# A change to a kernel

A Trainium2 kernel in raw Bass. Each change is traced through the code before it is run; then its result is given, and at the end why.

## The inputs

From the reference program:

~~~python
kernel_name = 'mk_gnn_preln_d4_gnn_r32_7aa908'
~~~

The reference program's inputs, by name, type and shape:

~~~text
x: float32 [1024, 128]
src: int32 [16384]
dst: int32 [16384]
edge_weight: float32 [16384]
L0_gnn_Wm1: float32 [256, 256]
L0_gnn_bm1: float32 [256]
L0_gnn_Wm2: float32 [256, 256]
L0_gnn_bm2: float32 [256]
L0_gnn_Wn1: float32 [512, 512]
L0_gnn_bn1: float32 [512]
L0_gnn_Wn2: float32 [512, 128]
L0_gnn_bn2: float32 [128]
L1_gnn_W0: float32 [128, 128]
L1_gnn_a_src0: float32 [4, 32]
L1_gnn_a_dst0: float32 [4, 32]
L1_gnn_b0: float32 [128]
L1_gnn_W1: float32 [128, 128]
L1_gnn_a_src1: float32 [4, 32]
L1_gnn_a_dst1: float32 [4, 32]
L1_gnn_b1: float32 [128]
L1_gnn_W2: float32 [128, 128]
L1_gnn_a_src2: float32 [4, 32]
L1_gnn_a_dst2: float32 [4, 32]
L1_gnn_b2: float32 [128]
L1_gnn_ln0_g: float32 [128]
L1_gnn_ln0_b: float32 [128]
L1_gnn_ln1_g: float32 [128]
L1_gnn_ln1_b: float32 [128]
L2_gnn_W: float32 [128, 128]
L2_gnn_b: float32 [128]
L3_gnn_W1: float32 [128, 128]
L3_gnn_b1: float32 [128]
L3_gnn_W2: float32 [128, 128]
L3_gnn_b2: float32 [128]
~~~

## The kernel

This version passes the check below. Parts that the changes do not touch are left out, as marked.

~~~python
from contextlib import ExitStack
import concourse.bass as bass
from concourse import mybir
from concourse.alu_op_type import AluOpType as ALU
P = 128
N, E, D = 1024, 16384, 128
NB = N // P
T = E // P
F2 = 2 * D
PAIR = 2 * P
NPAIR = E // PAIR + NB
NCH = 2 * NPAIR
NASK = NPAIR + 2
HEADS, C = 4, 32
CAP = 10
LN_EPS = 1e-5
SLOPE = 0.2
FRAC = 1.0 / 1024.0
FAR = -1e30
BANK = 512
fp32, bf16, fp16 = mybir.dt.float32, mybir.dt.bfloat16, mybir.dt.float16
i32, u32, i16 = mybir.dt.int32, mybir.dt.uint32, mybir.dt.int16
# ... lines 23 to 26 left out
        self.eng, self.sem, self.count, self.base = eng, sem, 0, 0
# ... lines 28 to 31 left out
def gnn_kernel(nc, I, out):
    ctx = ExitStack()
    with ctx:
        sems = {}
        def S(name):
            if name not in sems:
                sems[name] = ctx.enter_context(nc.semaphore(name))
            return sems[name]
        def sb(name, shape, dt=fp32):
            return ctx.enter_context(nc.sbuf_tensor(name, shape, dt))
        PS = ctx.enter_context(nc.psum_tensor("PS", [P, 8 * BANK], fp32))
        def bank(k, n=1):
# ... lines 44 to 50 stand in the diff
        notbefb = sb("notbefb", [P, P], bf16)
        ones = sb("ones", [P, P])
        onesb = sb("onesb", [P, P], bf16)
        x = sb("x", [P, NB, D])
        srci = sb("srci", [P, T], i32)
# ... lines 56 to 63 stand in the diff
        bm2r = sb("bm2r", [1, F2])
        h = sb("h", [P, NB, D + 1])
        hn = sb("hn", [P, NB, D])
        hnT = sb("hnT", [P, N])
        ssq = sb("ssq", [P, NB])
        nrm = sb("nrm", [P, NB])
        Ur = sb("Ur", [P, NB, D + 1])
        hT = sb("hT", [P, N])
        bst = sb("bst", [P, NB, 6])
        bmv = sb("bmv", [P, NB, 2])
        ve = sb("ve", [P, NB])
        sd = sb("sd", [P, NB])
        rstd = sb("rstd", [P, NB])
        rt = sb("rt", [P, NB])
        BT = sb("BT", [P, NB, N])
        bflat = BT[:].rearrange("p b n -> p (b n)")
        PQ = bflat[:, NB * N // 2:NB * N].rearrange("p (b t f) -> p b t f", b=NB, t=2)
# ... lines 81 to 89 stand in the diff
        pb = sb("pb", [P, NB])
        off = sb("off", [P, NB])
        pos = sb("pos", [P, T])
        posi = sb("posi", [P, T], i32)
        loi = sb("loi", [P, T], i32)
# ... lines 95 to 103 stand in the diff
        sew0 = sb("sew0", [P, NCH])
        sewv = sb("sewv", [P, NCH])
        sewb = sb("sewb", [P, NCH], bf16)
        ssrc = sb("ssrc", [P, NCH], i32)
# ... lines 108 to 110 left out
        srcl = sb("srcl", [P, NCH])
        dstf = sb("dstf", [P, NCH])
        valid = sb("valid", [P, NCH])
        rngp = sb("rngp", [P, 2, NCH])
        rngm = sb("rngm", [P, 2, NCH])
        rngf = sb("rngf", [P, 2, NPAIR])
        rngi = sb("rngi", [P, NPAIR], i32)
# ... lines 118 to 148 stand in the diff
        Acols = sb("Acols", [P, 3, 2 * HEADS])
# ... lines 150 to 176 stand in the diff
        b31 = sb("b31", [P, 1])
        b32 = sb("b32", [P, D])
        HP = msum[:].rearrange("p i n -> p (i n)").bitcast(bf16)[:, 0:3 * NB * (D + 1)]\
# ... lines 180 to 182 left out
        zT = TT[0]
        block = ctx.enter_context(nc.Block())
        @block.sync
        def _(eng):
            eng.dma_start(x[:], I["x"].rearrange("(b p) f -> p b f", p=P)).then_inc(S("x_loaded"), 16)
            eng.dma_start(srci[:], I["src"].rearrange("(p t) -> p t", t=T)).then_inc(S("edges_loaded"), 16)
            eng.dma_start(dsti[:], I["dst"].rearrange("(p t) -> p t", t=T)).then_inc(S("edges_loaded"), 16)
            eng.dma_start(ew, I["edge_weight"].rearrange("(p t) -> p t", t=T)).then_inc(S("edges_loaded"), 16)
            eng.dma_start(Wm1[:], I["L0_gnn_Wm1"].rearrange("(k p) n -> p k n", p=P)).then_inc(S("wm_loaded"), 16)
            eng.dma_start(Wm2[:], I["L0_gnn_Wm2"].rearrange("(k p) n -> p k n", p=P)).then_inc(S("wm_loaded"), 16)
            eng.dma_start(bm1[:], I["L0_gnn_bm1"].partition_broadcast(P)).then_inc(S("wm_loaded"), 16)
            eng.dma_start(bm2[:], I["L0_gnn_bm2"].rearrange("(a n) -> a n", a=1)).then_inc(S("wm_loaded"), 16)
            for l in range(3):
                eng.dma_start(Wg[:, l, :], I[f"L1_gnn_W{l}"]).then_inc(S("wg_loaded"), 16)
                for i, a in enumerate(("src", "dst")):
                    eng.dma_start(acol[:, l, i:i + 1], I[f"L1_gnn_a_{a}{l}"].rearrange("h (c o) -> (h c) o", o=1))\
# ... lines 199 to 206 stand in the diff
            eng.dma_start(Qtab.rearrange("(b p) f -> p b f", p=P), PQ[:, :, 1, :]).then_inc(S("tables_stored"), 16)
            eng.wait_ge(S("tables_stored"), 32)
            eng.dma_start(Wn2[:], I["L0_gnn_Wn2"].rearrange("(k p) n -> p k n", p=P)).then_inc(S("wn_loaded"), 16)
            for k in range(4):
                eng.dma_start(bn1[:, k:k + 1], I["L0_gnn_bn1"][k * P:(k + 1) * P].rearrange("(p o) -> p o", o=1))\
                   .then_inc(S("wn_loaded"), 16)
            eng.dma_start(bn2[:], I["L0_gnn_bn2"].partition_broadcast(P)).then_inc(S("wn_loaded"), 16)
            eng.dma_start(b2[:], I["L2_gnn_b"].partition_broadcast(P)).then_inc(S("w3_loaded"), 16)
            eng.dma_start(W3[:, 0, :], I["L3_gnn_W1"]).then_inc(S("w3_loaded"), 16)
            eng.dma_start(W3[:, 1, :], I["L3_gnn_W2"]).then_inc(S("w3_loaded"), 16)
            eng.dma_start(b31[:], I["L3_gnn_b1"].rearrange("(p o) -> p o", o=1)).then_inc(S("w3_loaded"), 16)
            eng.dma_start(b32[:], I["L3_gnn_b2"].partition_broadcast(P)).then_inc(S("w3_loaded"), 16)
            eng.wait_ge(S("gathers_over"), 1)
            eng.wait_ge(S("kept_out"), NB)
            eng.dma_start(Wn1, I["L0_gnn_Wn1"].rearrange("(k p) n -> p k n", p=P)).then_inc(S("wn_loaded"), 16)
# ... lines 222 to 225 left out
        def _(eng):
# ... lines 227 to 255 left out
            g.partition_all_reduce(rngm[:].rearrange("p a c -> p (a c)"), rngp[:].rearrange("p a c -> p (a c)"),
                                   P, bass.bass_isa.ReduceOp.max).then_inc(S("spans_reduced"), 1)
# ... lines 258 to 265 left out
                eng.wait_ge(S("slot0_landed"), 64 * i + 64)
                g.sem_inc(S("gathered"), 1)
            eng.wait_ge(S("slot1_landed"), 64 * rounds)
# ... lines 269 to 274 stand in the diff
            def layernorm(k):
                eng.wait_ge(S(f"{k}_var"), 1)
                a.activation(sd[:], ve[:], ACT.Sqrt).then_inc(S(f"{k}_sd"), 1)
            layernorm("ln0")
# ... lines 279 to 284 left out
            a.activation(hT[:], bank(0, 2), ACT.Copy).then_inc(S("ln0_hT"), 1)
# ... lines 286 to 290 left out
            for b in range(NB):
                a.activation(hn[:, b, :], h[:, b, 0:D], ACT.Copy, scale=nrm[:, b:b + 1]).then_inc(S("hn_ready"), 1)
            eng.wait_ge(S("hn_Tp"), 1)
            a.activation(hnT[:], bank(0, 2), ACT.Copy).then_inc(S("hnT_ready"), 1)
            for b in range(NB):
                eng.wait_ge(S("sim_done"), b + 1)
                a.activation(Esim[:, b, :], bank(2 + b % 2), ACT.Exp).then_inc(S("esim_ready"), 1)
            for b in range(NB):
                eng.wait_ge(S("u_done"), b + 1)
                a.activation(Ur[:, b, :], bank(b % 2)[:, 0:D + 1], ACT.Copy).then_inc(S("u_ready"), 1)
            eng.wait_ge(S("WgT_done"), 1)
            a.activation(WgT[:].rearrange("p l f -> p (l f)"), bank(4), ACT.Copy).then_inc(S("WgT_ready"), 1)
            a.activation(Wx[:, :, 0:D], Wg[:, 0:3, :], ACT.Copy).then_inc(S("Wx_ready"), 1)
# ... lines 304 to 309 left out
            a.activation(m1T[:].rearrange("p k e -> p (k e)"), bank(6), ACT.Relu).then_inc(S("m1_ready"), 1)
            def scaled_onehots(g):
# ... lines 312 to 315 left out
                a.activation(OHs32[:], OHs[:], ACT.Copy).then_inc(S("scaled_ready"), 1)
            with eng.Fori(0, NB) as b:
                g0 = eng.value_load(tabs[0:1, bass.ds(b, 1)], min_val=0, max_val=NPAIR - 2)
                end = eng.value_load(tabs[0:1, bass.ds(b + NB, 1)], min_val=1, max_val=NPAIR - 1)
                with eng.Fori(g0, end) as g:
# ... lines 321 to 324 left out
                    a.activation(m2s[:].rearrange("p k e -> p (k e)"), bank(7), ACT.Relu).then_inc(S("m2_ready"), 1)
                    eng.wait_ge(S("t_done"), g + 2)
                    a.activation(m1T[:].rearrange("p k e -> p (k e)"), bank(6), ACT.Relu).then_inc(S("m1_ready"), 1)
# ... lines 328 to 330 left out
                a.activation(msum[:, :, bass.ds(b * P, P)], bank(4)[:, 0:F2].rearrange("p (f n) -> p f n", f=2),
                             ACT.Copy)\
                    .then_inc(S("msum_out"), 1)
            for b in range(NB):
                eng.wait_ge(S("SKT_done"), b + 1)
                a.activation(SKT[:, :, b * P:(b + 1) * P],
                             bank(6 + b % 2).bitcast(bf16).rearrange("p (j n) -> p j n", j=NB), ACT.Copy,
                             scale=1.0 / FRAC).then_inc(S("SKT_ready"), 1)
# ... lines 339 to 344 stand in the diff
                a.activation(n1T[:, m, half * BANK:(half + 1) * BANK], bank(6 + i % 2), ACT.Relu, bias=bn1[:, m:m + 1])\
                    .then_inc(S("n1_ready"), 1)
# ... lines 347 to 385 stand in the diff
            transposed("ln5")
            eng.wait_ge(S("w3_loaded"), 80)
            for half in range(2):
                eng.wait_ge(S("z_done"), half + 1)
                a.activation(zT[:, half * BANK:(half + 1) * BANK], bank(6 + half), ACT.Relu, bias=b31[:])\
                    .then_inc(S("z_ready"), 1)
        @block.vector
        def _(eng):
            v = nc.vector
            link = Chain(eng, S("vector_chain"))
            def link_all(send):
                for b in range(NB):
                    last = send(b)
                link(last)
            def layernorm(k, src, dst, relu=True):
                link_all(lambda b: v.bn_stats(bst[:, b, :], src[:, b, :]))
                link_all(lambda b: v.bn_aggr(bmv[:, b, :], bst[:, b, :]))
                v.tensor_scalar(ve[:], bmv[:, :, 1], LN_EPS, None, ALU.add).then_inc(S(f"{k}_var"), 1)
                eng.wait_ge(S(f"{k}_sd"), 1)
                link(v.reciprocal(rstd[:], sd[:]))
                link(v.tensor_tensor(rt[:], rstd[:], rstd[:], ALU.mult))
                link(v.tensor_tensor(rt[:], rt[:], ve[:], ALU.mult))
                link(v.tensor_scalar(rt[:], rt[:], -0.5, 1.5, ALU.mult, ALU.add))
                link(v.tensor_tensor(rstd[:], rstd[:], rt[:], ALU.mult))
                link_all(lambda b: v.tensor_scalar(dst[:, b, 0:D], src[:, b, :], bmv[:, b, 0:1], rstd[:, b:b + 1],
# ... lines 411 to 416 stand in the diff
            link(v.memset(bm2p[:], 0.0))
            link(v.memset(h[:, :, D:D + 1], 1.0))
            eng.wait_ge(S("x_loaded"), 16)
            layernorm("ln0", x, h)
# ... lines 421 to 423 left out
            link_all(lambda b: v.tensor_scalar(H[:, b, :], blkf[:], float(b), None, ALU.is_equal))
# ... lines 425 to 434 left out
            v.tensor_copy(identb[:], ident[:]).then_inc(S("consts"), 1)
# ... lines 436 to 449 left out
            v.reciprocal(nrm[:], nrm[:]).then_inc(S("norms_inverted"), 1)
            eng.wait_ge(S("wg_loaded"), 16 * 17)
# ... lines 452 to 483 left out
            for t in range(T):
                u = t % RING
                if t >= RING:
                    eng.wait_ge(S("sort_free"), t - RING + 1)
# ... lines 488 to 491 left out
            eng.wait_ge(S("sort_free"), T)
# ... lines 493 to 495 left out
            v.tensor_scalar(sdst, paired(skey), N - 1, None, ALU.bitwise_and).then_inc(S("indices_ready"), 1)
            v.tensor_scalar(gsrc, paired(ssrc), 0, None, ALU.max).then_inc(S("indices_ready"), 1)
            v.tensor_copy(sewv[:], bank(5)[:, NCH:2 * NCH]).then_inc(S("sort_read"), 1)
# ... lines 499 to 505 left out
            v.tensor_tensor(rngp[:, 0, :], sew0[:], valid[:], ALU.mult).then_inc(S("spans_masked"), 1)
# ... lines 507 to 523 left out
            v.tensor_tensor(MS[:], G[:, 0, 0, :, :], G[:, 0, 1, :, :], ALU.add).then_inc(S("msg_ready"), 1)
# ... lines 525 to 550 left out
            v.tensor_tensor(MS[:], G[:, 1, 0, :, :], G[:, 1, 1, :, :], ALU.add).then_inc(S("msg_ready"), 1)
            with eng.Fori(0, NB) as b:
                g0 = eng.value_load(tabs[0:1, bass.ds(b, 1)], min_val=0, max_val=NPAIR - 2)
                end = eng.value_load(tabs[0:1, bass.ds(b + NB, 1)], min_val=1, max_val=NPAIR - 1)
                with eng.Fori(g0, end) as g:
# ... lines 556 to 571 left out
                    for k in range(2):
                        last = v.tensor_scalar(OHs[:, k, :], iotaN[:, 0:P], srcl[:, bass.ds(2 * g + 2 + k, 1)], None,
                                               ALU.is_equal)
                    last.then_inc(S("src_onehots"), 1)
                    eng.wait_ge(S("counts_added"), g + 2)
# ... lines 577 to 588 stand in the diff
            link(v.tensor_scalar(rden[:], rden[:], -1.0, None, ALU.mult))
            eng.wait_ge(S("SKT_done"), 1)
# ... lines 591 to 596 stand in the diff
            every = lambda ap: ap.unsqueeze(1).to_broadcast([P, NB, D])
            nodes = lambda k: bank(k, 2).rearrange("p (b f) -> p b f", f=D)
# ... lines 599 to 667 stand in the diff
                link(v.tensor_copy(HP[:, k, :, :], h[:] if k == 0 else Ur[:]))
                if k < 2:
                    link(v.tensor_tensor(Ur[:], h[:] if k == 0 else Ur[:], HP[:, k, :, :], ALU.subtract))
            v.tensor_copy(rank[:], rden[:, 0:2]).then_inc(S("HP_ready"), 1)
            eng.wait_ge(S("mean_done"), 1)
            link_all(lambda b: v.tensor_copy(cnt[:, b:b + 1],
                                             bank(4 + b // 3)[:, b % 3 * EXT + D:b % 3 * EXT + D + 1]))
            link(v.tensor_scalar(none[:], cnt[:], 1.0, -1.0, ALU.min, ALU.mult))
# ... lines 676 to 691 left out
            v.tensor_tensor(hT[:], hT[:], bank(4, 2), ALU.add).then_inc(S("wsum_ready"), 1)
# ... lines 693 to 696 left out
        def _(eng):
            t = nc.tensor
            def transpose_nodes(src, banks):
                for b in range(NB):
                    last = t.transpose(PS[:, banks * BANK + b * P:banks * BANK + (b + 1) * P], src[:, b, 0:D], ident[:])
                return last
# ... lines 703 to 705 left out
            t.matmul(bank(6)[:, NB:2 * NB], ones[:], tot[:], start=True, stop=True).then_inc(S("prefixed"), 1)
# ... lines 707 to 710 left out
            for b in range(NB):
                if b >= 2:
                    eng.wait_ge(S("PQ_ready"), b - 1)
                to = bank(2 + b % 2)
                t.matmul(to[:, 0:F2], hT[:, b * P:(b + 1) * P], Wm1[:, 0, :], start=True, stop=True)
                t.matmul(to[:, F2:2 * F2], hT[:, b * P:(b + 1) * P], Wm1[:, 1, :], start=True, stop=False)
                t.matmul(to[:, F2:2 * F2], ones[0:1, :], bm1[0:1, :], start=False, stop=True).then_inc(S("PQ_done"), 1)
# ... lines 718 to 723 left out
            def matched(b):
# ... lines 725 to 727 left out
                for i, m in enumerate(others):
                    col = b % (NB // 2) * P
# ... lines 730 to 732 left out
            for i in range(T):
                eng.wait_ge(S("sort_onehots"), i + 1)
                t.matmul(bank(5)[:, 0:2 * NCH], OHlo[:, i % RING, :], KV[:, i % RING, :, :].rearrange("p k c -> p (k c)"),
                         start=(i == 0), stop=(i == T - 1)).then_inc(S("sort_free"), 1)
# ... lines 737 to 748 left out
                if i == 96:
                    eng.wait_ge(S("wg_loaded"), 16 * 17)
# ... lines 751 to 772 left out
            def second_layer(k):
                to = bank(7)[:, k * F2:(k + 1) * F2]
# ... lines 775 to 789 left out
            with eng.Fori(0, NB) as b:
# ... lines 791 to 825 left out
                eng.wait_ge(S("counts_out"), b + 1)
# ... lines 827 to 843 left out
            for i in range(8):
                m, half = divmod(i, 2)
                if i >= 2:
                    eng.wait_ge(S("n1_ready"), i - 1)
                for c in range(4):
                    src = hT[:] if c == 0 else catT[c - 1]
                    last = t.matmul(bank(6 + i % 2), Wn1[:, c, m * P:(m + 1) * P], src[:, half * BANK:(half + 1) * BANK],
# ... lines 851 to 853 left out
            for b in range(NB):
                for m in range(4):
# ... lines 856 to 933 stand in the diff
                    for k in range(3):
                        w = D + 1 if k == 0 else D
                        last = t.matmul(bank(4 + b // 3)[:, b % 3 * EXT:b % 3 * EXT + w],
# ... lines 937 to 940 left out
            transpose_nodes(Y, 0).then_inc(S("agg_Tp"), 1)
# ... lines 942 to 982 left out
~~~

## The check

Each version is built for the chip and then run in the instruction-level simulator with its race detector on. The run must end, and the outputs must be finite and agree with the reference within bounds. A version can fail by a data race, a semaphore race, a deadlock, NaN or inf, wrong values, a read of memory that it has not written, or a refusal by the build. The simulator fills memory that was never written with NaN and refuses most reads of bytes that still belong to an earlier tile. The race detector takes semaphore waits and drains, with what follows from them, as order. Queue order serves between TensorE's matmuls and transposes, except in the row-tile case below; on another engine it does not order a compute instruction's write after an earlier compute instruction's read, whatever the distance. It also counts as data races, when nothing orders them, two engines on one PSUM bank and 32-partition quadrant, reads included; two matmuls from different row tiles of one tiling mode into one bank and quadrant; and two Pool instructions in which different Q7 cores both read or both write the same 16 partitions, the cores being counted from each operand's start partition. A wait on an engine's compute instruction covers its earlier compute instructions. Most reads of SBUF or PSUM bytes last written under another tensor's name are refused, padding included.

## Change 1, to the kernel above

~~~diff
--- before.py
+++ after.py
@@ -44,7 +44,8 @@
             return PS[:, k * BANK:(k + n) * BANK]
         pid = sb("pid", [P, 1])
         iota = sb("iota", [P, NCH])
-        iotaN = sb("iotaN", [P, N], fp16)
+        early = sb("early", [P, 2, 2 * F2])
+        iotaN = early[:, 0, :].bitcast(fp16)
         ident = sb("ident", [P, P])
         before = sb("before", [P, P])
         beforeb = sb("beforeb", [P, P], bf16)
@@ -56,8 +57,8 @@
         dsti = sb("dsti", [P, T], i32)
         carried = sb("carried", [P, 2, T])
         key, ew = carried[:, 0, :], carried[:, 1, :]
-        Wm1 = sb("Wm1", [P, 2, F2])
-        Wm2 = sb("Wm2", [P, 2, F2])
+        Wm = sb("Wm", [P, 2, 2, F2])
+        Wm1, Wm2 = Wm[:, 0, :, :], Wm[:, 1, :, :]
         bm1 = sb("bm1", [P, F2])
         bm2 = sb("bm2", [1, F2])
         bm2p = sb("bm2p", [P, F2], bf16)
@@ -81,9 +82,12 @@
         Esim = bflat[:, 0:NB * N // 2].rearrange("p (b n) -> p b n", b=NB)
         blki = sb("blki", [P, T], i32)
         blkf = sb("blkf", [P, T])
-        H = sb("H", [P, NB, T])
-        cs = sb("cs", [P, NB, T])
-        onesT = sb("onesT", [P, NB * T], bf16)
+        CT = sb("CT", [P, NB, N])
+        cflat = CT[:].rearrange("p b n -> p (b n)")
+        H = cflat[:, 0:N].rearrange("p (b t) -> p b t", b=NB)
+        cs = cflat[:, N:2 * N].rearrange("p (b t) -> p b t", b=NB)
+        onesT = cflat[:, 2 * N:2 * N + N // 2].bitcast(bf16)
+        CThigh = CT[:].bitcast(bf16).rearrange("p b (n t) -> p b n t", t=2)[:, :, :, 1]
         tot = sb("tot", [P, NB])
         npf = sb("npf", [P, NB])
         npi = sb("npi", [P, NB], i32)
@@ -95,9 +99,10 @@
         lo = sb("lo", [P, T])
         hi = sb("hi", [P, T])
         RING = 4
-        m2s = sb("m2s", [P, 2, F2])
+        late = sb("late", [P, 2, 2 * F2])
+        m2s = late[:, 0, :].rearrange("p (k f) -> p k f", k=2)
         OHlo = m2s[:].rearrange("p k f -> p (k f)").rearrange("p (r n) -> p r n", r=RING)
-        KV = sb("KV", [P, RING, 2, NCH])
+        KV = cflat[:, 3 * N:3 * N + RING * 2 * NCH].rearrange("p (r k c) -> p r k c", r=RING, k=2)
         tabs = sb("tabs", [P, 2 * NB + 1], i32)
         skey = sb("skey", [P, NCH], i32)
         sew = sb("sew", [P, 3, NCH])
@@ -118,31 +123,32 @@
         nfrom = sb("nfrom", [P, NPAIR])
         stg = sb("stg", [P, 2, 4], u32)
         G = sb("G", [P, 2, 2, 2, F2])
-        MS = sb("MS", [P, 2, F2])
-        m1T = sb("m1T", [P, 4, P])
-        OHs = sb("OHs", [P, 2, P], bf16)
-        OHs32 = sb("OHs32", [P, 2, P])
+        edge = sb("edge", [P, 2, 2 * F2])
+        MS = edge[:, 0, :].rearrange("p (k f) -> p k f", k=2)
+        m1T = edge[:, 1, :].rearrange("p (k e) -> p k e", k=4)
+        hots = sb("hots", [P, N], bf16)
+        OHs = hots[:, 0:PAIR].rearrange("p (k n) -> p k n", k=2)
+        OHe = hots[:, PAIR:N].rearrange("p (k j n) -> p k j n", k=2, j=3)
+        scratch = sb("scratch", [P, 2, PAIR])
+        OHs32, prod = (scratch[:, i, :].rearrange("p (k n) -> p k n", k=2) for i in range(2))
         OHc = sb("OHc", [P, 2, P], fp16)
-        OHe = sb("OHe", [P, 2, 3, P], bf16)
         OHd = sb("OHd", [P, 2, N + P], bf16)
-        prod = sb("prod", [P, 2, P])
         rank = sb("rank", [P, 2])
         keepv = sb("keepv", [P, 2])
         msum = sb("msum", [P, 2, N])
-        CT = sb("CT", [P, NB, N], i16)
         sqj = sb("sqj", [P, D])
         cntf = sb("cntf", [P, N])
         zeros = hn[:].rearrange("p b f -> p (b f)").bitcast(bf16)
         Ptab = nc.dram_tensor("Ptab", [N, F2], fp32, kind="Internal").ap()
         Qtab = nc.dram_tensor("Qtab", [N, F2], fp32, kind="Internal").ap()
         Wn1 = G[:].rearrange("p s t k f -> p (s t k f)").rearrange("p (k n) -> p k n", k=4)
-        Wn2 = sb("Wn2", [P, 4, D])
+        Wn2 = late[:, 1, :].rearrange("p (k n) -> p k n", k=4)
         bn1 = sb("bn1", [P, 4])
         bn2 = sb("bn2", [P, D])
         catT = [msum[:, 0, :], msum[:, 1, :], hnT[:]]
         n1T = sb("n1T", [P, 4, N])
         SK = n1T[:].rearrange("p m n -> p (m n)").bitcast(bf16).rearrange("p (b n) -> p b n", b=NB)
-        Wg = sb("Wg", [P, 4, D])
+        Wg = early[:, 1, :].rearrange("p (k n) -> p k n", k=4)
         WgT = sb("WgT", [P, 4, D])
         acol = sb("acol", [P, 3, 2])
         headm = sb("headm", [P, HEADS])
@@ -150,27 +156,36 @@
         EXT = D + 2 * HEADS
         Wx = sb("Wx", [P, 3, EXT])
         bg = sb("bg", [P, 3, D])
-        lng = sb("lng", [P, 2, D])
-        lnb = sb("lnb", [P, 2, D])
+        lng = sb("lng", [P, 2])
+        lnb = sb("lnb", [P, 2])
         identb = sb("identb", [P, P], bf16)
         HX = sb("HX", [P, NB, HEADS, C + 1])
         AL = sb("AL", [P, NB, 2 * HEADS])
         Sx = sb("Sx", [P, NB, HEADS])
-        zl = sb("zl", [P, NB, HEADS])
-        lz = sb("lz", [P, NB, HEADS])
         Aall = sb("Aall", [P, NB, HEADS])
-        Ball = sb("Ball", [P, NB, HEADS])
+        nmr = sb("nmr", [P, NB])
+        s2n = sb("s2n", [P, NB, HEADS])
         s8 = sb("s8", [P, NB, HEADS])
         s2 = sb("s2", [P, NB, HEADS])
         rden = sb("rden", [P, NB])
         mask = n1T[:].rearrange("p m n -> p (m n)").bitcast(bf16).rearrange("p (b n) -> p b n", b=NB)
         SKT = sb("SKT", [P, NB, N], bf16)
-        TT = [H[:].rearrange("p b t -> p (b t)"), cs[:].rearrange("p b t -> p (b t)")]
-        Eb = [cntf[:], hnT[:]]
-        EC = [G[:, i, :, :, :].rearrange("p t k f -> p (t k f)") for i in range(2)]
-        Brow = msum
-        junk = [OHd[:, i, 0:N] for i in range(2)]
-        OT = KV[:].rearrange("p r k c -> p (r k c)")[0:C + 1, 0:N]
+        RINGS = 3
+        TT = [early[:].rearrange("p i f -> p (i f)"), late[:].rearrange("p i f -> p (i f)"),
+              Ur[:].rearrange("p b f -> p (b f)")[:, 0:N]]
+        Eb = [cntf[:], hnT[:], Wm[:].rearrange("p w k f -> p (w k f)")]
+        EC = [G[:, i, :, :, :].rearrange("p t k f -> p (t k f)") for i in range(2)]\
+            + [edge[:].rearrange("p i f -> p (i f)")]
+        Crow = msum
+        junk = [hots[:], scratch[:].rearrange("p i f -> p (i f)").bitcast(bf16)]
+        UNITS = HEADS * NB
+        Srow = lambda hd: 0 if hd == 0 else 6
+        Arow = lambda hd: 2 + 2 * (hd % 2)
+        on_dve = lambda n: n >= UNITS - NB and n % 2 == 1
+        POOLED = sum(not on_dve(n) for n in range(UNITS))
+        pooled = lambda n: sum(not on_dve(m) for m in range(n))
+        held = lambda n: n - pooled(n)
+        OT = OHd[:].rearrange("p k n -> p (k n)").bitcast(fp32)[0:C + 1, 0:N]
         Y = hn
         b2 = sb("b2", [P, D])
         W3 = sb("W3", [P, 2, D])
@@ -199,8 +214,10 @@
                        .then_inc(S("wg_loaded"), 16)
                 eng.dma_start(bg[:, l, :], I[f"L1_gnn_b{l}"].partition_broadcast(P)).then_inc(S("wg_loaded"), 16)
             for l in range(2):
-                eng.dma_start(lng[:, l, :], I[f"L1_gnn_ln{l}_g"].partition_broadcast(P)).then_inc(S("wg_loaded"), 16)
-                eng.dma_start(lnb[:, l, :], I[f"L1_gnn_ln{l}_b"].partition_broadcast(P)).then_inc(S("wg_loaded"), 16)
+                eng.dma_start(lng[:, l:l + 1], I[f"L1_gnn_ln{l}_g"].rearrange("(p o) -> p o", o=1))\
+                   .then_inc(S("wg_loaded"), 16)
+                eng.dma_start(lnb[:, l:l + 1], I[f"L1_gnn_ln{l}_b"].rearrange("(p o) -> p o", o=1))\
+                   .then_inc(S("wg_loaded"), 16)
             eng.dma_start(Wg[:, 3, :], I["L2_gnn_W"]).then_inc(S("wg_loaded"), 16)
             eng.wait_ge(S("PQ_ready"), NB)
             eng.dma_start(Ptab.rearrange("(b p) f -> p b f", p=P), PQ[:, :, 0, :]).then_inc(S("tables_stored"), 16)
@@ -269,6 +286,15 @@
             g.sem_inc(S("gathered"), 1)
             eng.wait_ge(S("slot0_landed"), 64 * rounds)
             g.sem_inc(S("gathers_over"), 1)
+            for l in range(3):
+                for n in range(UNITS):
+                    if on_dve(n):
+                        continue
+                    eng.wait_ge(S("gat_exp"), POOLED * l + pooled(n) + 1)
+                    if n >= RINGS:
+                        eng.wait_ge(S("gat_pv"), UNITS * l + n - RINGS + 1)
+                    g.tensor_tensor(EC[n % RINGS], Eb[pooled(n) % RINGS], CT[:, n % NB, :], ALU.mult)\
+                     .then_inc(S("gat_ec"), 1)
         @block.scalar
         def _(eng):
             a = nc.scalar
@@ -339,6 +365,7 @@
             eng.wait_ge(S("catT_done"), 1)
             a.activation(catT[2], bank(4, 2), ACT.Copy).then_inc(S("catT_ready"), 1)
             eng.wait_ge(S("wn_loaded"), 16 * 7)
+            eng.wait_ge(S("loops_added"), 1)
             for i in range(8):
                 m, half = divmod(i, 2)
                 eng.wait_ge(S("n1_done"), i + 1)
@@ -347,39 +374,64 @@
             def transposed(k):
                 eng.wait_ge(S(f"{k}_Tp"), 1)
                 a.activation(hT[:], bank(0, 2), ACT.Copy).then_inc(S(f"{k}_hT"), 1)
+            def to_gat(k, gain, shift):
+                eng.wait_ge(S(f"{k}_scaled"), 1)
+                for b in range(NB // 2, NB):
+                    a.activation(h[:, b, 0:D], (x if k == "ln1" else Y)[:, b, :], ACT.Identity, bias=nmr[:, b:b + 1],
+                                 scale=rstd[:, b:b + 1]).then_inc(S("normed_act"), 1)
+                for half in range(2):
+                    eng.wait_ge(S(f"{k}_Tp"), half + 1)
+                    a.activation(hT[:, half * BANK:(half + 1) * BANK], bank(half), ACT.Relu, bias=shift, scale=gain)\
+                        .then_inc(S(f"{k}_hT"), 1)
             layernorm("ln1")
-            transposed("ln1")
+            to_gat("ln1", 1.0, 0.0)
             for l in range(3):
-                k = f"g{l}"
+                def distances(hd):
+                    eng.wait_ge(S("gat_rowD_done"), HEADS * l + hd + 1)
+                    a.activation(Crow[:, hd % 2, :], bank(Arow(hd), 2), ACT.Copy, scale=SLOPE - 1.0)\
+                        .then_inc(S("gat_rowC"), 1)
+                distances(0)
                 eng.wait_ge(S("gat_ext_done"), l + 1)
                 for i, nb in enumerate((3, 3, 2)):
                     ext = bank(4 + i)[:, 0:nb * EXT].rearrange("p (b c) -> p b c", c=EXT)
+                    a.activation(AL[:, 3 * i:3 * i + nb, :], ext[:, :, D:EXT], ACT.Copy)
                     a.activation(HX[:, 3 * i:3 * i + nb, :, 0:C], ext[:, :, 0:D].rearrange("p b (h c) -> p b h c", c=C),
-                                 ACT.Copy)
-                    a.activation(AL[:, 3 * i:3 * i + nb, :], ext[:, :, D:EXT], ACT.Copy).then_inc(S("gat_ext"), 1)
+                                 ACT.Copy).then_inc(S("gat_ext"), 1)
+                distances(1)
                 def sums_out(hd):
-                    eng.wait_ge(S("gat_pv"), HEADS * NB * l + NB * (hd + 1))
                     if hd:
                         eng.wait_ge(S("sumsT"), HEADS * l + hd)
-                    a.activation(OT, bank(6, 2)[0:C + 1, :], ACT.Copy).then_inc(S("sums"), 1)
-                for hd in range(HEADS):
-                    if hd >= 2:
-                        eng.wait_ge(S("gat_tt"), HEADS * NB * l + NB * (hd - 1))
-                    eng.wait_ge(S("gat_rowB_done"), HEADS * l + hd + 1)
-                    a.activation(Brow[:, hd % 2, :], bank(4, 2), ACT.Copy).then_inc(S("gat_rowB"), 1)
-                    for j in range(NB):
-                        n = NB * hd + j
-                        if hd and j == 1:
-                            sums_out(hd - 1)
-                        eng.wait_ge(S("gat_tt"), HEADS * NB * l + n + 1)
-                        if n >= 2:
-                            eng.wait_ge(S("gat_ec"), HEADS * NB * l + n - 1)
-                        a.activation(Eb[n % 2], TT[n % 2], ACT.Exp, bias=s2[:, j, hd:hd + 1])\
-                            .then_inc(S("gat_exp"), 1)
+                    eng.wait_ge(S("gat_pv_half"), HEADS * l + hd + 1)
+                    a.activation(OT[:, 0:BANK], bank(0)[0:C + 1, :], ACT.Copy).then_inc(S("sums"), 1)
+                    eng.wait_ge(S("gat_pv"), UNITS * l + NB * (hd + 1))
+                    a.activation(OT[:, BANK:N], bank(1)[0:C + 1, :], ACT.Copy).then_inc(S("sums"), 1)
+                def exponentials(n):
+                    eng.wait_ge(S("gat_bounded"), POOLED * l + pooled(n) + 1)
+                    a.activation(Eb[pooled(n) % RINGS], Eb[pooled(n) % RINGS], ACT.Exp, bias=1.0, scale=-1.0)\
+                        .then_inc(S("gat_exp"), 1)
+                for n in range(UNITS):
+                    hd, j = divmod(n, NB)
+                    eng.wait_ge(S("gat_tt"), UNITS * l + n + 1)
+                    if on_dve(n):
+                        if held(n):
+                            eng.wait_ge(S("gat_ec_dve"), (UNITS - POOLED) * l + held(n))
+                        a.activation(bank(6, 2), TT[n % RINGS], ACT.Exp, bias=s2[:, j, hd:hd + 1])\
+                            .then_inc(S("gat_exp_dve"), 1)
+                    else:
+                        if pooled(n) >= RINGS:
+                            eng.wait_ge(S("gat_ec"), POOLED * l + pooled(n) - RINGS + 1)
+                        a.activation(Eb[pooled(n) % RINGS], TT[n % RINGS], ACT.Relu, bias=s2n[:, j, hd:hd + 1], scale=-1.0)\
+                            .then_inc(S("gat_bounded"), 1)
+                    if n and not on_dve(n - 1):
+                        exponentials(n - 1)
+                    if hd and j == 3:
+                        sums_out(hd - 1)
+                    if hd and j == 4 and hd + 1 < HEADS:
+                        distances(hd + 1)
                 sums_out(HEADS - 1)
                 if l < 2:
                     layernorm(f"ln{l + 2}")
-                    transposed(f"ln{l + 2}")
+                    to_gat(f"ln{l + 2}", lng[:, l:l + 1], lnb[:, l:l + 1])
             layernorm("ln4")
             transposed("agg")
             layernorm("ln5")
@@ -411,6 +463,20 @@
                                                    ALU.subtract, ALU.mult))
                 if relu:
                     v.tensor_scalar(dst[:, :, 0:D], dst[:, :, 0:D], 0.0, None, ALU.max).then_inc(S(f"{k}_h"), 1)
+            def to_gat(k, src):
+                link_all(lambda b: v.bn_aggr(bmv[:, b, :], bst[:, b, :]))
+                v.tensor_scalar(ve[:], bmv[:, :, 1], LN_EPS, None, ALU.add).then_inc(S(f"{k}_var"), 1)
+                eng.wait_ge(S(f"{k}_sd"), 1)
+                link(v.reciprocal(rstd[:], sd[:]))
+                link(v.tensor_tensor(rt[:], rstd[:], rstd[:], ALU.mult))
+                link(v.tensor_tensor(rt[:], rt[:], ve[:], ALU.mult))
+                link(v.tensor_scalar(rt[:], rt[:], -0.5, 1.5, ALU.mult, ALU.add))
+                link(v.tensor_tensor(rstd[:], rstd[:], rt[:], ALU.mult))
+                v.scalar_tensor_tensor(nmr[:], bmv[:, :, 0], -1.0, rstd[:], ALU.mult, ALU.mult)\
+                    .then_inc(S(f"{k}_scaled"), 1)
+                for b in range(NB // 2):
+                    v.tensor_scalar(h[:, b, 0:D], src[:, b, :], bmv[:, b, 0:1], rstd[:, b:b + 1],
+                                    ALU.subtract, ALU.mult).then_inc(S("normed_dve"), 1)
             link(v.memset(ones[:], 1.0))
             link(v.memset(onesb[:], 1.0))
             link(v.memset(onesT[:], 1.0))
@@ -577,12 +643,13 @@
                     for k in range(2):
                         v.tensor_scalar(OHd[:, k, 0:N], iotaN[:], dstf[:, bass.ds(2 * g + 2 + k, 1)], None, ALU.is_equal)
                 eng.wait_ge(S("pair_done"), end + 1)
-                v.tensor_copy(cntf[:], bank(0, 2)).then_inc(S("counts_out"), 1)
+                ct = CT[:, bass.ds(b, 1), :].rearrange("p o n -> p (o n)")
+                whole = cntf[:, 0:N // 2].bitcast(i16)
+                v.tensor_scalar(ct, bank(0, 2), 1.0, None, ALU.mult).then_inc(S("counts_out"), 1)
                 eng.wait_ge(S("counts_out"), b + 1)
-                ct = CT[:, bass.ds(b, 1), :].rearrange("p o n -> p (o n)")
-                v.tensor_copy(ct, cntf[:]).then_inc(S("ct_out"), 1)
+                v.tensor_copy(whole, ct).then_inc(S("ct_out"), 1)
                 eng.wait_ge(S("ct_out"), b + 1)
-                v.tensor_tensor(SK[:, bass.ds(b, 1), :].rearrange("p o n -> p (o n)"), cntf[:], ct, ALU.subtract)\
+                v.tensor_tensor(SK[:, bass.ds(b, 1), :].rearrange("p o n -> p (o n)"), ct, whole, ALU.subtract)\
                     .then_inc(S("kept_out"), 1)
                 eng.wait_ge(S("kept_out"), b + 1)
             link(v.reciprocal(rden[:], Ur[:, :, D]))
@@ -591,6 +658,7 @@
             for b in range(NB):
                 v.scalar_tensor_tensor(hn[:, b, :], Ur[:, b, 0:D], rden[:, b:b + 1], h[:, b, 0:D], ALU.mult, ALU.add)\
                     .then_inc(S("u_final"), 1)
+            link_all(lambda b: v.tensor_tensor(CT[:, b, :], CT[:, b, :], SK[:, b, :], ALU.subtract))
             link_all(lambda b: v.tensor_tensor(CT[:, b, b * P:(b + 1) * P], CT[:, b, b * P:(b + 1) * P], ident[:],
                                                ALU.add))
             v.tensor_copy(rank[:], rden[:, 0:2]).then_inc(S("loops_added"), 1)
@@ -599,69 +667,80 @@
             eng.wait_ge(S("n2_done"), 1)
             link(v.tensor_tensor(Ur[:, :, 0:D], nodes(0), every(bn2[:]), ALU.add))
             link(v.scalar_tensor_tensor(x[:], Ur[:, :, 0:D], 0.0, x[:], ALU.max, ALU.add))
-            layernorm("ln1", x, h)
+            link_all(lambda b: v.bn_stats(bst[:, b, :], x[:, b, :]))
+            to_gat("ln1", x)
             for i in range(NB):
                 eng.wait_ge(S("maskT_done"), i + 1)
-                v.tensor_scalar(mask[:, i, :], bank(2 * (i % 2)).bitcast(i16), 0.5, FAR, ALU.is_lt, ALU.mult)\
+                v.tensor_scalar(mask[:, i, :], bank(2 + i % 2).bitcast(i16), 0.5, FAR, ALU.is_lt, ALU.mult)\
                     .then_inc(S("mask_ready"), 1)
             eng.wait_ge(S("mask_ready"), NB)
             for l in range(3):
-                k = f"g{l}"
-                for hd in range(HEADS):
+                def maxima(hd, blocks):
                     eng.wait_ge(S("gat_rowS_done"), HEADS * l + hd + 1)
-                    for i in range(NB):
+                    for i in blocks:
                         n = NB * hd + i
                         if n >= 2:
-                            eng.wait_ge(S("gat_smax"), HEADS * NB * l + n - 1)
-                        v.tensor_tensor_reduce(junk[n % 2], bank(2 * (hd % 2), 2), mask[:, i, :], 1.0, 2 * FAR,
+                            eng.wait_ge(S("gat_smax"), UNITS * l + n - 1)
+                        v.tensor_tensor_reduce(junk[n % 2], bank(Srow(hd), 2), mask[:, i, :], 1.0, 2 * FAR,
                                                ALU.add, ALU.max, Sx[:, i, hd:hd + 1]).then_inc(S("gat_smax"), 1)
-                eng.wait_ge(S("gat_smax"), HEADS * NB * l + NB * HEADS)
+                def columns(hd):
+                    eng.wait_ge(S("gat_smax"), UNITS * l + NB * (hd + 1))
+                    dcol = AL[:, :, HEADS + hd]
+                    d8, below = (bank(Srow(hd))[:, i * NB:(i + 1) * NB] for i in range(2))
+                    link(v.tensor_scalar(d8, dcol, 1.0 - SLOPE, None, ALU.mult))
+                    link(v.scalar_tensor_tensor(below, Sx[:, :, hd], -SLOPE, d8, ALU.mult, ALU.add))
+                    v.scalar_tensor_tensor(Aall[:, :, hd], Sx[:, :, hd], -1.0, below, ALU.mult, ALU.min)                        .then_inc(S("cols_ready"), 1)
+                def divide(hd, half):
+                    o = bank(Arow(hd))[:, 0:NB * (C + 1)].rearrange("p (b c) -> p b c", c=C + 1)[:, half, :]
+                    link(v.reciprocal(rden[:, half], o[:, :, C]))
+                    return v.tensor_tensor(Y[:, half, hd * C:(hd + 1) * C], o[:, :, 0:C],
+                                           rden[:, half].unsqueeze(2).to_broadcast([P, half.stop - half.start, C]),
+                                           ALU.mult)
+                maxima(0, range(NB))
                 eng.wait_ge(S("gat_ext"), 3 * l + 3)
-                dcol = AL[:, :, HEADS:2 * HEADS]
-                link(v.tensor_tensor(zl[:], dcol, Sx[:], ALU.add))
-                link(v.scalar_tensor_tensor(lz[:], zl[:], SLOPE, zl[:], ALU.mult, ALU.max))
-                link(v.tensor_tensor(Aall[:], dcol, lz[:], ALU.subtract))
-                link(v.scalar_tensor_tensor(Ball[:], dcol, SLOPE, lz[:], ALU.mult, ALU.subtract))
                 link(v.tensor_scalar(s8[:], AL[:, :, 0:HEADS], 1.0 - SLOPE, None, ALU.mult))
-                v.tensor_scalar(s2[:], AL[:, :, 0:HEADS], SLOPE, None, ALU.mult).then_inc(S("cols_ready"), 1)
-                eng.wait_ge(S("cols_ready"), l + 1)
-                def weighted(n):
-                    eng.wait_ge(S("gat_exp"), HEADS * NB * l + n + 1)
-                    if n >= 2:
-                        eng.wait_ge(S("gat_pv"), HEADS * NB * l + n - 1)
-                    v.scalar_tensor_tensor(EC[n % 2], Eb[n % 2], 2.0, CT[:, n % NB, :], ALU.min, ALU.mult)\
-                        .then_inc(S("gat_ec"), 1)
-                def divide(hd):
-                    eng.wait_ge(S("sumsT"), HEADS * l + hd + 1)
-                    o = bank(4)[:, 0:NB * (C + 1)].rearrange("p (b c) -> p b c", c=C + 1)
-                    link(v.reciprocal(rden[:], o[:, :, C]))
-                    v.tensor_tensor(Y[:, :, hd * C:(hd + 1) * C], o[:, :, 0:C],
-                                    rden[:].unsqueeze(2).to_broadcast([P, NB, C]), ALU.mult)\
-                        .then_inc(S("head_divided"), 1)
-                    eng.wait_ge(S("head_divided"), HEADS * l + hd + 1)
-                for n in range(NB * HEADS):
+                link(v.tensor_scalar(s2[:], AL[:, :, 0:HEADS], SLOPE, None, ALU.mult))
+                link(v.tensor_scalar(s2n[:], AL[:, :, 0:HEADS], -SLOPE, 1.0, ALU.mult, ALU.add))
+                columns(0)
+                for n in range(UNITS):
                     hd, j = divmod(n, NB)
                     if j == 0:
                         eng.wait_ge(S("gat_rowA_done"), HEADS * l + hd + 1)
-                        eng.wait_ge(S("gat_rowB"), HEADS * l + hd + 1)
-                    if n >= 2:
-                        eng.wait_ge(S("gat_exp"), HEADS * NB * l + n - 1)
-                    v.scalar_tensor_tensor(TT[n % 2], bank(2 * (hd % 2), 2), s8[:, j, hd:hd + 1], Brow[:, hd % 2, :],
-                                           ALU.add, ALU.max).then_inc(S("gat_tt"), 1)
-                    if n:
-                        weighted(n - 1)
-                    if j == 3 and hd:
-                        divide(hd - 1)
-                weighted(NB * HEADS - 1)
-                divide(HEADS - 1)
-                link(v.tensor_tensor(Y[:], Y[:], every(bg[:, l, :]), ALU.add))
+                        eng.wait_ge(S("gat_rowC"), HEADS * l + hd + 1)
+                    if n >= RINGS and on_dve(n - RINGS):
+                        eng.wait_ge(S("gat_exp_dve"), (UNITS - POOLED) * l + held(n - RINGS) + 1)
+                    elif n >= RINGS:
+                        eng.wait_ge(S("gat_bounded"), POOLED * l + pooled(n - RINGS) + 1)
+                    v.scalar_tensor_tensor(TT[n % RINGS], Crow[:, hd % 2, :], s8[:, j, hd:hd + 1], bank(Arow(hd), 2),
+                                           ALU.max, ALU.add).then_inc(S("gat_tt"), 1)
+                    if hd + 1 < HEADS and j < 6:
+                        maxima(hd + 1, ((0,), (1, 2), (3,), (4, 5), (6,), (7,))[j])
+                        if j == 5:
+                            columns(hd + 1)
+                    if on_dve(n - 1):
+                        eng.wait_ge(S("gat_exp_dve"), (UNITS - POOLED) * l + held(n))
+                        eng.wait_ge(S("gat_pv"), UNITS * l + n - RINGS)
+                        v.scalar_tensor_tensor(EC[(n - 1) % RINGS], bank(6, 2), 2.0, CT[:, (n - 1) % NB, :],
+                                               ALU.min, ALU.mult).then_inc(S("gat_ec_dve"), 1)
+                    if hd and j == 3:
+                        eng.wait_ge(S("sumsT"), HEADS * l + hd)
+                        divide(hd - 1, slice(0, NB)).then_inc(S("head_divided"), 1)
+                eng.wait_ge(S("gat_exp_dve"), (UNITS - POOLED) * (l + 1))
+                eng.wait_ge(S("gat_pv"), UNITS * l + UNITS - RINGS)
+                v.scalar_tensor_tensor(EC[(UNITS - 1) % RINGS], bank(6, 2), 2.0, CT[:, NB - 1, :],
+                                       ALU.min, ALU.mult).then_inc(S("gat_ec_dve"), 1)
+                for i in range(2):
+                    half = slice(i * NB // 2, (i + 1) * NB // 2)
+                    eng.wait_ge(S("last_sumsT"), 2 * l + i + 1)
+                    link(divide(HEADS - 1, half))
+                    if l == 2:
+                        link(v.tensor_tensor(x[:, half, :], x[:, half, :], Y[:, half, :], ALU.add))
+                    else:
+                        for b in range(half.start, half.stop):
+                            last = v.bn_stats(bst[:, b, :], Y[:, b, :])
+                        link(last)
                 if l < 2:
-                    layernorm(f"ln{l + 2}", Y, h, relu=False)
-                    hf = h[:, :, 0:D]
-                    link(v.tensor_tensor(hf, hf, every(lng[:, l, :]), ALU.mult))
-                    link(v.tensor_tensor(hf, hf, every(lnb[:, l, :]), ALU.add))
-                    v.tensor_scalar(hf, hf, 0.0, None, ALU.max).then_inc(S(f"ln{l + 2}_h"), 1)
-            link(v.tensor_tensor(x[:], x[:], Y[:], ALU.add))
+                    to_gat(f"ln{l + 2}", Y)
             layernorm("ln4", x, h)
             eng.wait_ge(S("ln4_h"), 1)
             for k in range(3):
@@ -856,78 +935,95 @@
                     last = t.matmul(PS[:, b * P:(b + 1) * P], n1T[:, m, b * P:(b + 1) * P], Wn2[:, m, :],
                                     start=(m == 0), stop=(m == 3))
             last.then_inc(S("n2_done"), 1)
-            eng.wait_ge(S("ln1_h"), 1)
-            transpose_nodes(h, 0).then_inc(S("ln1_Tp"), 1)
-            eng.wait_ge(S("ln1_hT"), 1)
+            def normed(k, turn):
+                for half in range(2):
+                    for i in range(NB // 2):
+                        b = half * NB // 2 + i
+                        eng.wait_ge(S("normed_act" if half else "normed_dve"), turn * NB // 2 + i + 1)
+                        last = t.transpose(PS[:, b * P:(b + 1) * P], h[:, b, 0:D], ident[:])
+                    last.then_inc(S(f"{k}_Tp"), 1)
+            normed("ln1", 0)
             eng.wait_ge(S("loops_added"), 1)
             for i in range(NB):
                 if i >= 2:
                     eng.wait_ge(S("mask_ready"), i - 1)
                 for j in range(NB):
-                    last = t.transpose(bank(2 * (i % 2)).bitcast(bf16)[:, j * P:(j + 1) * P],
-                                       CT[:, j, i * P:(i + 1) * P].bitcast(bf16), identb[:])
+                    last = t.transpose(bank(2 + i % 2).bitcast(bf16)[:, j * P:(j + 1) * P],
+                                       CThigh[:, j, i * P:(i + 1) * P], identb[:])
                 last.then_inc(S("maskT_done"), 1)
             eng.wait_ge(S("mask_ready"), NB)
             eng.wait_ge(S("Wx_ready"), 2)
             for l in range(3):
-                k = f"g{l}"
+                k = f"ln{l + 1}"
                 if l:
-                    eng.wait_ge(S(f"ln{l + 1}_h"), 1)
-                    transpose_nodes(h, 0).then_inc(S(f"ln{l + 1}_Tp"), 1)
-                    eng.wait_ge(S(f"ln{l + 1}_hT"), 1)
-                for b in range(NB):
-                    last = t.matmul(bank(4 + b // 3)[:, b % 3 * EXT:(b % 3 + 1) * EXT], hT[:, b * P:(b + 1) * P],
-                                    Wx[:, l, :], start=True, stop=True)
-                last.then_inc(S("gat_ext_done"), 1)
-                for hd in range(HEADS):
-                    if hd >= 2:
-                        eng.wait_ge(S("gat_smax"), HEADS * NB * l + NB * (hd - 1))
-                    for half in range(2):
-                        last = t.matmul(bank(2 * (hd % 2) + half),
-                                        Wx[:, l, D + hd:D + hd + 1].to_broadcast([P, P]),
-                                        hT[:, half * BANK:(half + 1) * BANK], start=True, stop=True)
-                    last.then_inc(S("gat_rowS_done"), 1)
-                eng.wait_ge(S("cols_ready"), l + 1)
-                eng.wait_ge(S("gat_ext"), 3 * l + 3)
+                    normed(k, l)
+                def row(to, col, half):
+                    return t.matmul(bank(to + half), Wx[:, l, D + col:D + col + 1].to_broadcast([P, P]),
+                                    hT[:, half * BANK:(half + 1) * BANK], start=True, stop=True)
+                def sources(hd):
+                    row(Srow(hd), hd, 0)
+                    row(Srow(hd), hd, 1).then_inc(S("gat_rowS_done"), 1)
+                def distances(hd):
+                    row(Arow(hd), HEADS + hd, 0)
+                    row(Arow(hd), HEADS + hd, 1).then_inc(S("gat_rowD_done"), 1)
                 def rows(hd):
-                    if hd:
-                        eng.wait_ge(S("gat_rowB"), HEADS * l + hd)
-                    if hd >= 2:
-                        eng.wait_ge(S("gat_tt"), HEADS * NB * l + NB * (hd - 1))
+                    eng.wait_ge(S("cols_ready"), HEADS * l + hd + 1)
+                    eng.wait_ge(S("gat_rowC"), HEADS * l + hd + 1)
                     for b in range(NB):
-                        last = t.matmul(PS[:, 4 * BANK + b * P:4 * BANK + (b + 1) * P],
-                                        Ball[:, b, hd:hd + 1].to_broadcast([P, P]), ident[:], start=True, stop=True)
-                    last.then_inc(S("gat_rowB_done"), 1)
-                    for b in range(NB):
-                        to = 2 * (hd % 2) * BANK + b * P
+                        to = Arow(hd) * BANK + b * P
                         last = t.matmul(PS[:, to:to + P], Aall[:, b, hd:hd + 1].to_broadcast([P, P]), ident[:],
                                         start=True, stop=True)
                     last.then_inc(S("gat_rowA_done"), 1)
-                def sums_transposed(hd):
-                    eng.wait_ge(S("sums"), HEADS * l + hd + 1)
-                    eng.wait_ge(S("gat_rowB"), HEADS * l + min(hd + 2, HEADS))
-                    for i in range(NB):
-                        last = t.transpose(bank(4)[:, i * (C + 1):(i + 1) * (C + 1)], OT[:, i * P:(i + 1) * P],
+                def sums_transposed(hd, half):
+                    for i in range(half * NB // 2, (half + 1) * NB // 2):
+                        last = t.transpose(bank(Arow(hd))[:, i * (C + 1):(i + 1) * (C + 1)], OT[:, i * P:(i + 1) * P],
                                            ident[0:C + 1, 0:C + 1])
-                    last.then_inc(S("sumsT"), 1)
+                    return last
+                eng.wait_ge(S(f"{k}_hT"), 1)
+                row(Srow(0), 0, 0)
+                eng.wait_ge(S(f"{k}_hT"), 2)
+                row(Srow(0), 0, 1).then_inc(S("gat_rowS_done"), 1)
+                distances(0)
+                for b in range(NB):
+                    to = bank(4 + b // 3)[:, b % 3 * EXT:(b % 3 + 1) * EXT]
+                    t.matmul(to, hT[:, b * P:(b + 1) * P], Wx[:, l, :], start=True, stop=False)
+                    last = t.matmul(to[:, 0:D], ones[0:1, :], bg[0:1, l, :], start=False, stop=True)
+                last.then_inc(S("gat_ext_done"), 1)
+                eng.wait_ge(S("gat_ext"), 3 * l + 3)
+                distances(1)
+                sources(1)
                 rows(0)
-                rows(1)
-                for n in range(NB * HEADS):
+                for n in range(UNITS):
                     hd, j = divmod(n, NB)
                     if j == 0 and hd:
-                        eng.wait_ge(S("sums"), HEADS * l + hd)
-                    eng.wait_ge(S("gat_ec"), HEADS * NB * l + n + 1)
+                        eng.wait_ge(S("sums"), 2 * (HEADS * l + hd))
+                    if on_dve(n):
+                        eng.wait_ge(S("gat_ec_dve"), (UNITS - POOLED) * l + held(n) + 1)
+                    else:
+                        eng.wait_ge(S("gat_ec"), POOLED * l + pooled(n) + 1)
                     for half in range(2):
-                        last = t.matmul(bank(6 + half)[0:C + 1, :], HX[:, j, hd, :],
-                                        EC[n % 2][:, half * BANK:(half + 1) * BANK],
+                        last = t.matmul(bank(half)[0:C + 1, :], HX[:, j, hd, :],
+                                        EC[n % RINGS][:, half * BANK:(half + 1) * BANK],
                                         start=(j == 0), stop=(j == NB - 1))
+                        if j == NB - 1 and half == 0:
+                            last.then_inc(S("gat_pv_half"), 1)
                     last.then_inc(S("gat_pv"), 1)
                     if j == 0 and hd:
-                        sums_transposed(hd - 1)
-                    if j == 3 and hd and hd + 1 < HEADS:
-                        eng.wait_ge(S("head_divided"), HEADS * l + hd)
+                        eng.wait_ge(S("gat_tt"), UNITS * l + NB * hd)
+                        sums_transposed(hd - 1, 0)
+                        sums_transposed(hd - 1, 1).then_inc(S("sumsT"), 1)
+                    if j == 1 and hd and hd + 1 < HEADS:
+                        eng.wait_ge(S("head_divided"), (HEADS - 1) * l + hd)
+                        distances(hd + 1)
+                    if j == 2 and hd + 1 < HEADS:
                         rows(hd + 1)
-                sums_transposed(HEADS - 1)
+                        if hd + 2 < HEADS:
+                            sources(hd + 2)
+                eng.wait_ge(S("sums"), 2 * HEADS * l + 2 * HEADS - 1)
+                eng.wait_ge(S("gat_tt"), UNITS * l + UNITS)
+                sums_transposed(HEADS - 1, 0).then_inc(S("last_sumsT"), 1)
+                eng.wait_ge(S("sums"), 2 * HEADS * l + 2 * HEADS)
+                sums_transposed(HEADS - 1, 1).then_inc(S("last_sumsT"), 1)
             eng.wait_ge(S("HP_ready"), 1)
             for b in range(NB):
                 for j in range(NB):
~~~

### Trace

1. Hunks in order. Names: `early` holds `iotaN` and `Wg`; `Wm` joins Wm1 and Wm2; `CT` becomes fp32 [P, 8, 1024] and hosts `H`, `cs`, `onesT`, `KV`; `late` holds `m2s` and `Wn2`; `edge` holds `MS` and `m1T`; `hots` and `scratch` hold one-hots; `lng`/`lnb` become columns; `RINGS = 3` for `TT`, `Eb`, `EC`; `OT` moves onto `OHd`; helpers `on_dve`, `pooled`, `held` appear. Sync: the two ln loads are rearranged. Pool: a new EC product loop. Scalar: a `loops_added` wait, `to_gat`, a new layer loop with `gat_bounded`, `gat_exp`, `gat_exp_dve`. Vector: `to_gat`, new count split, new `maxima`/`columns`/`divide`. TensorE: `normed`, masks in banks 2 and 3, a new layer loop with `sumsT` and `last_sumsT`.

2. View sizes. NPAIR = 64 + 8 = 72, so NCH = 144. `KV` spans 3*1024 to 3072 + 4*2*144 = 4224, inside 8192. `H` and `cs` need 8*128 = 1024 each; `onesT` needs 1024 bf16 = 512 words. `iotaN` is 512 words seen as 1024 fp16. `OT` needs 1024 of `OHd`'s 1152 words. All fit.

3. Does the count split lose a value? `v.tensor_scalar(ct, bank(0, 2), 1.0, ...)`, then `whole` as i16, then `ct - whole` into SK. Each step waits on the previous (`counts_out`, `ct_out`, `kept_out`, each b + 1). Later `CT - SK` restores whole counts. SK shares bytes with n1T, so scalar's writes of n1T must follow that subtraction; the added `eng.wait_ge(S("loops_added"), 1)` orders them, and Vector reaches that increment before it waits for `n2_done`.

4. Mask. `CThigh` takes the upper bf16 of each fp32 count; 8*128 bf16 fill one 2 KiB bank, 2 + i % 2. Vector reads it as i16, and positive counts give positive integers. Reuse waits for `mask_ready` i - 1, which covers the earlier mask of that bank.

5. `Wg[:, 3, :]` lies in `early`, which `TT[0]` overwrites. The lines that use L2's weight are left out, so whether it is read after the layers cannot be settled.

6. Layer 0 start. PE writes the head 0 source row to banks 0 and 1 and distances to 2 and 3, the extended products to 4 to 6, then waits for `gat_ext` 3 before `distances(1)` (banks 4, 5) and `sources(1)` (banks 6, 7). `rows(0)` overwrites banks 2 and 3 only after `gat_rowC` 1. PV starts in bank 0 after `gat_ec` 1, itself after `cols_ready` 1, which covers the maxima reads and the scratch columns in bank 0. The d8/below operands put at most one tensor input in PSUM per instruction, as the Trainium skill's PSUM page asks of VectorE.

7. Rings. `on_dve` holds for n = 25, 27, 29, 31, so POOLED = 28. Scalar rewrites Eb slot pooled(n) % 3 after `gat_ec` reaches pooled(n) - 2, the previous user's product. The in-place Exp waits on `gat_bounded`. Pool at n = 3 waits for `gat_pv` 1, and Vector at n = 26 waits for `gat_pv` 23 before unit 25's product, whose slot unit 22 used. The slots close.

8. Can PE at n = 2 stall Vector? `rows(1)` waits for `cols_ready` 2, which Vector gives at n = 5. Vector's n = 5 needs only `gat_bounded` 3, available without more PV work. No cycle there.

9. Now the head handover in layer 0. At n = 8 PE runs `sums_transposed(hd - 1, 1).then_inc(S("sumsT"), 1)`: count 1. Vector at n = 11 waits for `eng.wait_ge(S("sumsT"), HEADS * l + hd)` = 1, divides, `head_divided` = 1. PE at n = 9 waits for `(HEADS - 1) * l + hd` = 1. Heads 2 and 3 give sumsT 2 and 3 against waits of 2 and 3. The fourth head is transposed after the loop with `.then_inc(S("last_sumsT"), 1)`, twice, on another semaphore.

10. Does `sumsT` then keep pace with the multiplier HEADS = 4? Its only printed increment sits under `if j == 0 and hd`, so hd = 1, 2, 3: three per layer. After layer 0 it stands at 3. `head_divided` likewise rises by 3, and its wait uses HEADS - 1; the `sumsT` waits use HEADS.

11. Layer 1 by hand. PE at n = 8 raises `sumsT` to 4. Vector at n = 11 (hd = 1, j = 3) waits for 4*1 + 1 = 5 and stops. PE at n = 9 (j = 1, hd = 1) waits for `head_divided` 3*1 + 1 = 4, but the count is 3 and the fourth comes only from the divide behind Vector's wait. The next `sumsT` increment is at PE's n = 16, behind that wait. Scalar meets `sums_out` for hd = 1 only at n = 19, asking `sumsT` for 4 + 1 = 5 as well, and cannot lower the need. So PE and Vector wait on each other, with no other engine giving either semaphore.

12. Could layer 0 fail before that with a race? `sums_transposed(0, ...)` writes bank 2 after `gat_tt` 8, so Vector's reads of banks 2 and 3 are done. `distances(2)` rewrites those banks after `head_divided` 1. Crow[0] is rewritten at scalar's n = 12, after `gat_tt` 13, past head 0's last read. `sources(2)` writes banks 6 and 7 after `cols_ready` 2, past maxima(1). Units 25, 27, 29 and 31 put Exp output in banks 6 and 7 after `gat_tt` 26, past columns(3); each later one waits for `gat_ec_dve`. OT is rewritten after `sumsT` hd. All closed.

13. Layer 1 entry. `normed` waits use turn*4 + i + 1, with four Vector and four scalar increments per turn. `h` halves and `nmr` are read after `{k}_scaled`; banks 0 and 1 are rewritten by the row matmuls after `{k}_hT` 1 and 2. Nothing fails on the way to step 11.

14. Weighing. The `sumsT` multiplier disagrees with the three increments per layer, and the stall is certain on every schedule at layer 1, head 1. The Wg overlap is unseen, and would matter only after the third layer, which is never reached. Forecast: the run will stop in a deadlock between TensorE and Vector.

Verdict before the run: it deadlocks (chance of passing: 3 in 100).

### Result

The version failed with a data race.

~~~text
PsumBankConflict: PSUM bank conflict (core 0): PE WRITE(PS) and the earlier DVE READ(PS) both use PSUM bank 4, partitions 0-31, and nothing orders them: the earlier instruction is DVE instruction #1436 and engine PE is only synchronized with DVE instructions through #1434.
Prior Instruction I-2354 : DVE TensorTensor wait:S[vector_chain]>=111 out=[dt.float32@hn_set+96:[[1024, 128], [128, 4], [1, 32]]] in=[dt.float32@PS_set+2048:[[4096, 128], [33, 4], [1, 32]], dt.float32@rden_set:[[8, 128], [1, 4], [0, 32]]] op=AluOpType.mult  update:S[vector_chain]++1
Current Instruction I-4032 :  PE Matmult wait:S[sums]>=8 out=[dt.float32@PS_set+2180:[[4096, 128], [1, 33]]] in=[dt.float32@ident_set:[[128, 33], [1, 33]], dt.float32@OHd_set+512:[[1152, 33], [1, 128]]] start_tensor_calc=True stop_tensor_calc=True is_transpose=True tile_size=(64, 128) tile_position=(0, 0) 
~~~

## Trying a fix

The message sets TensorE's transpose after `S[sums]>=8` against DVE's multiply reading bank 4. Both belong to head 3 in layer 0, by that wait for `sums` 8 and the output at `hn_set+96`; `Arow(3)` is 4. The changed tail signals `last_sumsT` after the first half. `divide(HEADS - 1, half)` then reads bank 4 while `sums_transposed(HEADS - 1, 1)` writes column 132 onward of that bank. Disjoint columns do not help: a PSUM conflict goes by bank and quadrant. A repair must separate the banks or delay a side. Bank 5 is free once `gat_tt` reaches 32, and using it keeps the halves overlapped.

Behind it lies step 11's deadlock: `sumsT` rises three times per layer, but Vector and `sums_out` wait for `HEADS * l + hd`. Both waits need `HEADS - 1`.

~~~diff
--- before.py
+++ after.py
@@ -401,5 +401,5 @@
                 def sums_out(hd):
                     if hd:
-                        eng.wait_ge(S("sumsT"), HEADS * l + hd)
+                        eng.wait_ge(S("sumsT"), (HEADS - 1) * l + hd)
                     eng.wait_ge(S("gat_pv_half"), HEADS * l + hd + 1)
                     a.activation(OT[:, 0:BANK], bank(0)[0:C + 1, :], ACT.Copy).then_inc(S("sums"), 1)
@@ -691,6 +691,6 @@
                     link(v.scalar_tensor_tensor(below, Sx[:, :, hd], -SLOPE, d8, ALU.mult, ALU.add))
                     v.scalar_tensor_tensor(Aall[:, :, hd], Sx[:, :, hd], -1.0, below, ALU.mult, ALU.min)                        .then_inc(S("cols_ready"), 1)
-                def divide(hd, half):
-                    o = bank(Arow(hd))[:, 0:NB * (C + 1)].rearrange("p (b c) -> p b c", c=C + 1)[:, half, :]
+                def divide(hd, half, at=0):
+                    o = bank(Arow(hd) + at)[:, 0:NB * (C + 1)].rearrange("p (b c) -> p b c", c=C + 1)[:, half, :]
                     link(v.reciprocal(rden[:, half], o[:, :, C]))
                     return v.tensor_tensor(Y[:, half, hd * C:(hd + 1) * C], o[:, :, 0:C],
@@ -724,5 +724,5 @@
                                                ALU.min, ALU.mult).then_inc(S("gat_ec_dve"), 1)
                     if hd and j == 3:
-                        eng.wait_ge(S("sumsT"), HEADS * l + hd)
+                        eng.wait_ge(S("sumsT"), (HEADS - 1) * l + hd)
                         divide(hd - 1, slice(0, NB)).then_inc(S("head_divided"), 1)
                 eng.wait_ge(S("gat_exp_dve"), (UNITS - POOLED) * (l + 1))
@@ -733,5 +733,5 @@
                     half = slice(i * NB // 2, (i + 1) * NB // 2)
                     eng.wait_ge(S("last_sumsT"), 2 * l + i + 1)
-                    link(divide(HEADS - 1, half))
+                    link(divide(HEADS - 1, half, i))
                     if l == 2:
                         link(v.tensor_tensor(x[:, half, :], x[:, half, :], Y[:, half, :], ALU.add))
@@ -975,7 +975,7 @@
                                         start=True, stop=True)
                     last.then_inc(S("gat_rowA_done"), 1)
-                def sums_transposed(hd, half):
+                def sums_transposed(hd, half, at=0):
                     for i in range(half * NB // 2, (half + 1) * NB // 2):
-                        last = t.transpose(bank(Arow(hd))[:, i * (C + 1):(i + 1) * (C + 1)], OT[:, i * P:(i + 1) * P],
+                        last = t.transpose(bank(Arow(hd) + at)[:, i * (C + 1):(i + 1) * (C + 1)], OT[:, i * P:(i + 1) * P],
                                            ident[0:C + 1, 0:C + 1])
                     return last
@@ -1024,5 +1024,5 @@
                 sums_transposed(HEADS - 1, 0).then_inc(S("last_sumsT"), 1)
                 eng.wait_ge(S("sums"), 2 * HEADS * l + 2 * HEADS)
-                sums_transposed(HEADS - 1, 1).then_inc(S("last_sumsT"), 1)
+                sums_transposed(HEADS - 1, 1, 1).then_inc(S("last_sumsT"), 1)
             eng.wait_ge(S("HP_ready"), 1)
             for b in range(NB):
~~~

The final halves now use banks 4 and 5, so Vector's first division and TensorE's second transpose no longer meet. Bank 5's row readers are covered by `gat_tt`, and the next layer writes it only after `normed_dve`. The corrected waits match three `sumsT` increments per layer. The other per-layer counts agree. What remains open is the unseen use of `Wg[:, 3, :]`, which `TT[0]` overwrites, and other left-out lines; a pass is still the likelier outcome. Chance of passing: 77 in 100.

The patched version passed the check.

The run confirms that the patched version completes all three layers without a race or stall; it was not run on a chip. The patch cures the fault: the last head's halves use separate banks, and their overlap stays. It gives up nothing but the use of bank 5 for the second half. No run tested the two corrected `sumsT` waits alone, so the deadlock behind the race rests on the count.

## Why change 1 failed

The rule is in the check and in the Trainium skill's PSUM page: two engines conflict by bank and 32-partition quadrant. The page reports `PSUM_COLLISION` and mostly wrong read data for a TensorE write against a VectorE read, so a chip is harmed where the two overlap (not run). Before the change, one `sumsT` increment came after all eight blocks of a head, so the divide could not meet them.

The trace in hindsight. Step 12 went wrong. It checked the `sums_transposed(0, ...)` handover and ended "All closed", without visiting the split tail, although step 9 had noted the two `last_sumsT` increments. Writing out `eng.wait_ge(S("sums"), 2 * HEADS * l + 2 * HEADS)` beside `eng.wait_ge(S("last_sumsT"), 2 * l + i + 1)` would have shown that the second transposes wait for Scalar's copies and for nothing that follows Vector's first divide.

Step 13's "Nothing fails on the way to step 11" is therefore false, and step 14's forecast falls with it, since the race lies at the end of layer 0.

Steps 10 and 11 hold on a recount. The failing run never reached that stall, because the race stopped it first; the patched version no longer has it.

To carry over. When a change splits a PSUM result into parts so that another engine can start on the first, check that TensorE's later writes use another bank or other 32-partition quadrants, or wait for that engine's access; different columns of one bank do not separate them.
